# A change to a kernel

A Trainium2 kernel in raw Bass. Each change is traced through the code before it is run; then its result is given, and at the end why.

## The inputs

From the reference program:

~~~python
kernel_name = 'mk_adaln_ffn_d1_seqx_r4_5651e8'
_drawn_inputs = setup_inputs
def setup_inputs(seed: int=0):
    np.random.seed(seed)
    _w = jnp.asarray
    def _rec_inputs():
        import jax
        import jax.numpy as jnp
        _rk = jax.random.key(seed)
        x = 7.22e-05 + 1 * jax.random.normal(jax.random.fold_in(_rk, 1), (8, 512, 256), jnp.float32)
        _lenS = 512 - jax.random.randint(jax.random.fold_in(_rk, 7), (8,), 0, max(1, 512 // 4) + 1, jnp.int32)
        _lenS2 = 512 - jax.random.randint(jax.random.fold_in(_rk, 8), (8,), 0, max(1, 512 // 4) + 1, jnp.int32)
        cond_2048 = 0.997298 + 0.498944 * jax.random.normal(jax.random.fold_in(_rk, 11), (8, 512), jnp.float32)
        return (x, cond_2048)
    x, cond_2048 = _rec_inputs()
    def _L0_cond_setup():
        import jax, jax.numpy as jnp
        import numpy as np
        EPS_IN = 1e-05
        EPS_DM = 1e-08
        def _dcoef(weight, style):
            return jax.lax.rsqrt(jnp.einsum('oi,bi->bo', jnp.square(weight), jnp.square(style)) + EPS_DM)
        key = jax.random.key(seed)
        ks = jax.random.split(key, 7)
        B, S, H = (8, 256, 256)
        lim = 1.0 / np.sqrt(H)
        u = lambda k, shp: jax.random.uniform(k, shp, jnp.float32, -lim, lim)
        return {'x': jax.random.normal(ks[0], (B, S, H), jnp.float32), 'q_weight': u(ks[1], (H, H)), 'k_weight': u(ks[2], (H, H)), 'v_weight': u(ks[3], (H, H)), 'w_weight': u(ks[4], (H, H)), 'u_weight': u(ks[5], (H, H)), 'styles': jax.random.normal(ks[6], (B, 2 * H), jnp.float32) * 0.5 + 1.0, 'num_heads': 16}
    _L0_cond_all = _L0_cond_setup()
    _L0_cond_in = {k: v for k, v in _L0_cond_all.items() if k in ('q_weight', 'k_weight', 'v_weight', 'w_weight', 'u_weight')}
    del _L0_cond_all
    def _L0_ffn_setup():
        import jax, jax.numpy as jnp
        import numpy as np
        INT8_MAX = 127.0
        def _absmax_scale(x, axes):
            amax = jnp.max(jnp.abs(x), axis=axes, keepdims=True)
            return jnp.maximum(amax, 1e-12) / INT8_MAX
        key = jax.random.key(seed)
        k1, k2 = jax.random.split(key)
        lhs = jax.random.normal(k1, (4, 2048, 256), dtype=jnp.float32)
        rhs = jax.random.normal(k2, (256, 256), dtype=jnp.float32)
        return {'lhs': lhs, 'rhs': rhs}
    _L0_ffn_all = _L0_ffn_setup()
    _L0_ffn_in = {k: v for k, v in _L0_ffn_all.items() if k in ('rhs',)}
    del _L0_ffn_all
    return {'x': x, 'cond_2048': cond_2048, 'L0_cond_q_weight': _L0_cond_in['q_weight'], 'L0_cond_k_weight': _L0_cond_in['k_weight'], 'L0_cond_v_weight': _L0_cond_in['v_weight'], 'L0_cond_w_weight': _L0_cond_in['w_weight'], 'L0_cond_u_weight': _L0_cond_in['u_weight'], 'L0_ffn_rhs': _L0_ffn_in['rhs']}
def setup_inputs(seed=0):
    import zlib
    import numpy as np
    out = dict(_drawn_inputs(seed))
    spreads = {}
    factors = {}
    for name, (base, spread) in spreads.items():
        noise = np.random.default_rng([zlib.crc32(name.encode()), seed]).standard_normal(out[name].shape)
        drawn = base * np.exp(spread * noise) if base else spread * noise
        out[name] = jnp.asarray(drawn.astype(out[name].dtype))
    for name, factor in factors.items():
        out[name] = (out[name] * factor).astype(out[name].dtype)
    return out
~~~

## The kernel

This version passes the check below. Parts that the changes do not touch are left out, as marked.

~~~python
from contextlib import ExitStack
import concourse.bass as bass
from concourse import mybir
F32 = mybir.dt.float32
F32R = mybir.dt.float32r
BF16 = mybir.dt.bfloat16
I32 = mybir.dt.int32
ALU = mybir.AluOpType
ACT = mybir.ActivationFunctionType
AX = mybir.AxisListType
P = 128
INT8_MAX = 127.0
BF16_ONES = 0x803F80 / 2.0 ** 23
MAGIC = 1.5 * 2.0 ** 23
EPS_NORM, EPS_DEMOD, EPS_AMAX = 1e-5, 1e-8, 1e-12
SAFE_SCORE = 60.0
Q_PARTS = (0, 0, 0, 1, 1, 2)
K_PARTS = (2, 0, 1, 1, 0, 0)
UPPER_BITS = -4096
PART_PRODUCTS = ((0, 0), (0, 1), (1, 0))
WQ, WK, WV, WW, WU = range(5)
class Tally:
    def __init__(self, sem):
        self.sem, self.base, self.count = sem, 0, 0
    def value(self):
        return self.base + self.count
    def loop(self, index, per_turn):
        self.start, self.per_turn = self.value(), per_turn
        self.base, self.count = index * per_turn + self.start, 0
    def end_loop(self, turns):
        assert self.count == self.per_turn, (self.count, self.per_turn)
        self.base, self.count = self.start + turns * self.per_turn, 0
def adaln_ffn_kernel(nc, x, cond, wq, wk, wv, ww, wu, rhs, out):
    B, S, H = x.shape
    NH, D = 16, H // 16
    KT = S // P
    HC = H // P
    G = NH // 4
    HG = P // D
    NB = len(Q_PARTS)
    BIAS = NB * D
    ROWS = BIAS + 3
    DV = 32
    ROUNDS = G * KT
    UNITS = 2 * ROUNDS
    SETUP_USES, ROW_USES, RHS_USES, A_USES, Z_USES = 7, 2, 3, 12, 12
    STEP_USES = A_USES + Z_USES
    NW = 3
    M_USES = NH * KT + 1
    STACK = 2 * NB * 16
    no_shift_dram = nc.dram_tensor("no_shift_dram", (3, NH, S), BF16).ap()
    rows_dram = nc.dram_tensor("rows_dram", (B, 3, H), F32).ap()
    ctx = ExitStack()
    with ctx:
        def sb(name, shape, dt=F32):
            return ctx.enter_context(nc.sbuf_tensor(name, shape, dt))
        def sem(name):
            return ctx.enter_context(nc.semaphore(name))
# ... lines 59 to 99 left out
        k_stack = sb("k_stack", [P, 2, NH, S], BF16)
        row_max = sb("row_max", [P, KT, NH])
        shift = sb("shift", [NH, 3, S], BF16)
        shift_rest = sb("shift_rest", [NH, S])
        probs = sb("probs", [P, 2, 4, S])
        o_t = sb("o_t", [P, G, S])
        setup = q_stack[:, 1, :, :].rearrange("p h t -> p (h t)").bitcast(F32)
        w_nat = setup[:, 0:5 * HC * H].rearrange("p (m c i) -> p m c i", m=5, c=HC)
        rhs_nat = setup[:, 5 * HC * H:6 * HC * H].rearrange("p (c o) -> p c o", c=HC)
        rhs_t = setup[:, 6 * HC * H:7 * HC * H].rearrange("p (c o) -> p c o", c=HC)
        rhs_diag = setup[:, 7 * HC * H:7 * HC * H + HC * P].rearrange("p (c o) -> p c o", c=HC)
        probs_flat = probs[:, :, :, :].rearrange("p r j t -> p (r j t)")
        w_sq = probs_flat[:, 0:5 * HC * H].rearrange("p (m c i) -> p m c i", m=5, c=HC)
        no_shift = probs_flat[0:NH, 5 * HC * H:5 * HC * H + 3 * S // 2]
        cond_nat = probs_flat[0:B, 5 * HC * H + 3 * S // 2:5 * HC * H + 3 * S // 2 + 2 * H]
        qkv_t = o_t[:, :, :].rearrange("p g t -> p (g t)")[:, 0:3 * HC * H].rearrange(
            "p (m c o) -> p m c o", m=3, c=HC)
        w_t = [qkv_t[:, m, :, :] for m in range(3)] + [w_out_t[:, m, :, :] for m in range(2)]
        inv_den = sb("inv_den", [P, KT, NH])
        o_nat = sb("o_nat", [P, KT, H])
        o_t2 = sb("o_t2", [P, HC, S])
        amax = sb("amax", [P, KT])
        y_scale = sb("y_scale", [P, KT])
        y_inv = sb("y_inv", [P, KT])
        y_q = o_nat
        demod_rows = o_nat[:, :, :].rearrange("p k h -> p (k h)")[0:B, 0:3 * H].rearrange(
            "b (m o) -> b m o", m=3)
        y_qt = sb("y_qt", [P, HC, S], BF16)
        res = rest[:, 2:4, :].rearrange("p n t -> p (n t)").rearrange("p (k h) -> p k h", k=KT)
        x_res = sb("x_res", [P, KT, H])
        scores = ctx.enter_context(nc.psum_tensor("scores", [P, 4, S], F32))
        o_acc = ctx.enter_context(nc.psum_tensor("o_acc", [P, S], F32))
        work = ctx.enter_context(nc.psum_tensor("work", [P, NW, S], F32))
        w_loaded = [sem(f"w_loaded{m}") for m in range(5)]
        rhs_loaded, wv_loaded, cond_loaded = sem("rhs_loaded"), sem("wv_loaded"), sem("cond_loaded")
        rows_stored, rows_loaded, style_loaded = sem("rows_stored"), sem("rows_loaded"), sem("style_loaded")
        x_loaded, res_loaded, pool_stored = sem("x_loaded"), sem("res_loaded"), sem("pool_stored")
        stack_loaded = [sem(f"stack_loaded{g}") for g in range(HC)]
        shift_loaded = sem("shift_loaded")
        pool_setup, const_ready = sem("pool_setup"), sem("const_ready")
        demod_summed, root_ready, demod_ready = sem("demod_summed"), sem("root_ready"), sem("demod_ready")
        wt_ready, w_sq_ready, rhs_ready, ones_ready = sem("wt_ready"), sem("w_sq_ready"), sem("rhs_ready"), sem("ones_ready")
        cols_ready, demod_rows_ready = sem("cols_ready"), sem("demod_rows_ready")
        work_ready, work_freed = sem("work_ready"), sem("work_freed")
        col_ready, xs_ready, wvs_ready, wd_ready = sem("col_ready"), sem("xs_ready"), sem("wvs_ready"), sem("wd_ready")
        var_ready, rstd_ready, xn_ready, xt_ready = sem("var_ready"), sem("rstd_ready"), sem("xn_ready"), sem("xt_ready")
        hi_ready, mid_ready, low_ready = sem("hi_ready"), sem("mid_ready"), sem("low_ready")
        squares_ready, norms_summed, norms_ready = sem("squares_ready"), sem("norms_summed"), sem("norms_ready")
        flag_ready, fold_ready, v_ready = sem("flag_ready"), sem("fold_ready"), sem("v_ready")
        m_ready, m_freed = sem("m_ready"), sem("m_freed")
        shift_ready, last_stored = sem("shift_ready"), sem("last_stored")
        k_split, inverse_ready, demod_step = sem("k_split"), sem("inverse_ready"), sem("demod_step")
        st_ready, exp_done, pv_done, o_saved = sem("st_ready"), sem("exp_done"), sem("pv_done"), sem("o_saved")
        on_ready, ot_ready, yq_ready, yqt_ready = sem("on_ready"), sem("ot_ready"), sem("yq_ready"), sem("yqt_ready")
        res_ready, res_added = sem("res_ready"), sem("res_added")
        dve_step = sem("dve_step")
        spare = sem("spare")
        FULL = ([("on", q) for q in range(KT)] + [("ot", i) for i in range(2)] + [("xt", c) for c in range(HC)]
                + [("rows", n) for n in range(ROW_USES)] + [("rhs", n) for n in range(RHS_USES)]
                + [("y", 0), ("y", 1), ("q", 0), ("k", 0), ("q", 1), ("fold", 0), ("k", 1), ("v", 0), ("bound", 0)]
                + [("v", k) for k in range(1, KT)] + [("yqt", i) for i in range(2)] + [("ffn", 0), ("ffn", 1)])
        A_KINDS = ("xt", "fold", "q", "k", "bound", "v")
        assert len(FULL) == STEP_USES + ROW_USES + RHS_USES
        def uses(has_a, has_z, prologue=False):
            def kept(kind):
                own = {"rows": prologue, "rhs": not prologue and not has_z}
                return own[kind] if kind in own else has_a if kind in A_KINDS else has_z
            return {u: n for n, u in enumerate([u for u in FULL if kept(u[0])])}
        def uses_before(t):
            return t * STEP_USES + (FIRST_STEP + A_USES + RHS_USES - STEP_USES)
        FIRST_STEP = SETUP_USES + A_USES + ROW_USES
        PAIRS = (B - 2) // 2
        def run_steps(eng, step, tally=None, per_turn=0):
            step(None, 0, has_a=True, has_z=False, base=SETUP_USES, bank=SETUP_USES, prologue=True)
            step(0, 0, has_a=True, has_z=False, base=FIRST_STEP, bank=FIRST_STEP)
            with eng.Fori(0, PAIRS) as pair:
                if tally is not None:
                    tally.loop(pair, per_turn)
                for odd in range(2):
                    t = pair * 2 + (1 + odd)
                    step(t, (1 + odd) % 2, has_a=True, has_z=True, base=uses_before(t), bank=uses_before(1 + odd))
            if tally is not None:
                tally.end_loop(PAIRS)
            step(B - 1, (B - 1) % 2, has_a=False, has_z=True, base=uses_before(B - 1), bank=uses_before(B - 1))
        LAST_Z = uses_before(B - 1) + Z_USES
        block = ctx.enter_context(nc.Block())
        @block.sync
        def _(sp):
            def load_x(a):
                sp.dma_start(x_sb[:, :, :], x[a].rearrange("(k p) h -> p k h", p=P)).then_inc(x_loaded, 16)
                sp.dma_start(rows[:, 0, :], cond[a, 0:H].partition_broadcast(P)).then_inc(style_loaded, 16)
            def load_rows(a):
                sp.dma_start(rows[:, 1:4, :], rows_dram[a].partition_broadcast(P)).then_inc(rows_loaded, 16)
# ... lines 193 to 204 left out
            def wait(semaphore, value):
                sp.wait_ge(semaphore, value)
                sp.sem_inc(spare, 1)
            def step(t, par, has_a, has_z, base, bank, prologue=False):
                a = 0 if prologue else t + 1
                pa = 0 if prologue else 1 - par
                if has_a:
                    if not prologue:
                        wait(v_ready, a * KT)
                        wait(wd_ready, a)
                        if has_z:
                            wait(xt_ready, a * 2)
                            load_x(a)
                        load_rows(a)
                if has_z:
                    z = t - 1
                    wait(res_added, z * 2 + 2)
                    sp.dma_start(x_res[:, :, :], x[z].rearrange("(k p) h -> p k h", p=P)).then_inc(res_loaded, 16)
                if has_a:
                    if not prologue and not (isinstance(t, int) and t == 0):
                        wait(exp_done, t * UNITS)
                    for n in range(4):
# ... lines 227 to 257 left out
        def _(pool):
# ... lines 259 to 274 left out
            def demodulation():
# ... lines 276 to 298 left out
                pool.wait_ge(cols_ready, 2)
            def step(t, par, has_a, has_z, base, bank, prologue=False):
                at = uses(has_a, has_z, prologue)
                a = 0 if prologue else t + 1
                pa = 0 if prologue else 1 - par
                if has_a:
                    pool.wait_ge(var_ready, a + 1)
                    nc.gpsimd.tensor_tensor(rstd[:, :], var_eps[:, :], half[:, :].broadcast_to([P, KT]), ALU.pow).then_inc(rstd_ready, 1)
                    if prologue:
                        demodulation()
                    if not prologue:
                        pool.wait_ge(flag_ready, a)
                        pool.wait_ge(low_ready, a * 4)
                    nc.gpsimd.tensor_copy(col_now[:, :], cols[:, a, :]).then_inc(col_ready, 1)
                    pool.wait_ge(col_ready, a + 1)
                    pool.wait_ge(wv_loaded, 16)
                    if not prologue:
                        pool.wait_ge(fold_ready, a)
                    pool.sem_inc(spare, 1)
                    for c in range(HC):
                        last = nc.gpsimd.tensor_scalar(wv_scaled[:, c, :], wv_nat[:, c, :], col_now[:, 2 + c:3 + c],
                                                       None, ALU.mult)
                    last.then_inc(wvs_ready, 1)
                    for n in range(4):
                        pool.wait_ge(mid_ready, a * 4 + (n + 1))
# ... lines 324 to 328 left out
                    for c in range(HC):
                        last = nc.gpsimd.tensor_tensor(w_demod[:, pa, c, :], w_t[WW][:, c, :], rows[:, 2, :], ALU.mult)
                    last.then_inc(wd_ready, 1)
                if has_z:
                    add_residual(t - 1)
                    store(t - 1)
            def add_residual(z):
                pool.wait_ge(res_loaded, z * 16 + 16)
                for i in range(2):
                    two = slice(2 * i, 2 * i + 2)
                    pool.wait_ge(res_ready, z * 2 + (i + 1))
                    nc.gpsimd.tensor_tensor(res[:, two, :], res[:, two, :], x_res[:, two, :], ALU.add
                                            ).then_inc(res_added, 1)
            def store(z):
                pool.wait_ge(res_added, z * 2 + 4)
                pool.sem_inc(spare, 1)
                nc.gpsimd.dma_start(out[z].rearrange("(k p) h -> p k h", p=P), res[:, :, :]).then_inc(pool_stored, 16)
# ... lines 346 to 348 left out
        def _(act):
# ... lines 350 to 358 left out
            def high_part(a, n, base, bank, at, prologue):
                use = at[("k" if n % 2 else "q", n // 2)]
                act.wait_ge(work_ready, base + (use + 1))
                if n % 2 == 0:
                    act.wait_ge(col_ready, a + 1)
                if not prologue:
                    act.wait_ge(stack_loaded[n // 2], a * STACK)
                scale = col_now[:, n // 2:n // 2 + 1] if n % 2 == 0 else 1.0
                nc.scalar.activation(parts[:, n, 0, :], work[:, (bank + use) % NW, :], ACT.Copy,
                                     scale=scale).then_inc(hi_ready, 1)
            def save_o(t, g):
                act.wait_ge(pv_done, t * ROUNDS + KT * (g + 1))
                nc.scalar.activation(o_t[:, g, :], o_acc[:, :], ACT.Copy).then_inc(o_saved, 1)
            def step(t, par, has_a, has_z, base, bank, prologue=False):
                at = uses(has_a, has_z, prologue)
                if prologue:
                    for n in range(4):
                        high_part(0, n, base, bank, at, True)
                    return
                for r in range(ROUNDS):
                    for u in (2 * r, 2 * r + 1):
                        act.wait_ge(st_ready, t * UNITS + (u + 1))
                        if u % 2 == 0 and (r >= 2 or has_z):
                            act.wait_ge(pv_done, t * ROUNDS + (r - 1))
                        pair = 2 * (u % 2)
                        nc.scalar.activation(probs[:, r % 2, pair:pair + 2, :], scores[:, pair:pair + 2, :],
                                             ACT.Exp).then_inc(exp_done, 1)
                    if r % KT == 0 and r > 0:
                        save_o(t, r // KT - 1)
                    if r == 0 and has_z:
                        save_o(t - 1, G - 1)
                    if has_a and 7 <= r <= 10:
                        high_part(t + 1, r - 7, base, bank, at, False)
            run_steps(act, step)
            save_o(B - 1, G - 1)
        @block.vector
        def _(dve):
            chain = Tally(dve_step)
            def link(instruction):
                instruction.then_inc(dve_step, 1)
                chain.count += 1
                dve.wait_ge(dve_step, chain.value())
            def use_wait(n):
                dve.wait_ge(work_ready, n + 1)
            def bank_of(n):
                return work[:, n % NW, :]
            def split(hi, lo, value):
                top = upper[:, :] if len(hi.shape) == 2 else upper[:, :].rearrange("p (c o) -> p c o", c=HC)
                link(nc.vector.tensor_scalar(top.bitcast(I32), value.bitcast(I32), UPPER_BITS, None, ALU.bitwise_and))
                nc.vector.tensor_copy(hi, top)
                link(nc.vector.tensor_tensor(lo, value, top, ALU.subtract))
            def modulate_and_measure(a):
                dve.wait_ge(x_loaded, a * 16 + 16)
                dve.wait_ge(style_loaded, a * 16 + 16)
                link(nc.vector.tensor_tensor(x_sb[:, :, :], x_sb[:, :, :],
                                             rows[:, 0, :].unsqueeze(1).broadcast_to([P, KT, H]), ALU.mult))
                dve.sem_inc(xs_ready, 1)
                for k in range(KT):
                    last = nc.vector.bn_stats(stats[:, k, :], x_sb[:, k, :])
                link(last)
                dve.sem_inc(spare, 1)
                for k in range(KT):
                    last = nc.vector.bn_aggr(mv[:, k, :], stats[:, k, :])
                link(last)
                nc.vector.tensor_scalar(var_eps[:, :], mv[:, :, 1], EPS_NORM, None, ALU.add).then_inc(var_ready, 1)
            def normalise_x(a):
                dve.wait_ge(rstd_ready, a + 1)
                for k in range(KT):
                    last = nc.vector.tensor_scalar(x_sb[:, k, :], x_sb[:, k, :], mv[:, k, 0:1], rstd[:, k:k + 1],
                                                   ALU.subtract, ALU.mult)
                last.then_inc(xn_ready, 1)
            def demodulation_rows(ready):
                link(nc.vector.tensor_copy(demod_rows[:, 0:2, :],
                                           ready("rows", 0)[0:B, :].rearrange("b (m o) -> b m o", m=2)))
                dve.sem_inc(work_freed, 1)
                link(nc.vector.tensor_copy(demod_rows[:, 2, :], ready("rows", 1)[0:B, 0:H]))
                dve.sem_inc(work_freed, 1)
                dve.sem_inc(demod_rows_ready, 1)
            def right_operand(ready):
                link(nc.vector.tensor_copy(rhs_t[:, :, :], ready("rhs", 0).rearrange("p (c k) -> p c k", c=HC)))
                dve.sem_inc(work_freed, 1)
                link(nc.vector.tensor_reduce(rhs_amax[:, :], rhs_t[:, :, :], AX.X, ALU.max, apply_absolute_value=True))
                link(nc.vector.tensor_scalar(rhs_scale[:, :], rhs_amax[:, :], EPS_AMAX, 1.0 / INT8_MAX, ALU.max, ALU.mult))
                link(nc.vector.reciprocal(rhs_inv[:, :], rhs_scale[:, :]))
                for c in range(HC):
                    link(nc.vector.tensor_scalar(rhs_t[:, c, :], rhs_t[:, c, :], rhs_inv[:, c:c + 1], -INT8_MAX,
                                                 ALU.mult, ALU.max))
                link(nc.vector.tensor_scalar(rhs_t[:, :, :], rhs_t[:, :, :], INT8_MAX, MAGIC, ALU.min, ALU.add))
                dve.wait_ge(const_ready, 2)
                for c in range(HC):
                    last = nc.vector.tensor_scalar(rhs_diag[:, c, :], ident[:, :], rhs_scale[:, c:c + 1], None, ALU.mult)
                last.then_inc(rhs_ready, 1)
                nc.vector.tensor_scalar(rhs_q[:, :, :], ready("rhs", 1).rearrange("p (c o) -> p c o", c=HC), MAGIC, None,
                                        ALU.subtract).then_inc(work_freed, 1)
                nc.vector.tensor_copy(rhs_scale_row[:, :], ready("rhs", 2)[:, 0:H]).then_inc(work_freed, 1)
            link(nc.vector.memset(head_ones[:, :], 0.0))
            dve.wait_ge(const_ready, 2)
            with nc.allow_low_precision("sums of zeros and one 1"):
                link(nc.vector.tensor_reduce(head_ones[:, 0:HG], ident[:, :].rearrange("p (d h) -> p h d", h=HG), AX.X,
                                             ALU.add))
            use_wait(0)
            link(nc.vector.tensor_copy(cond_t[:, :, :], bank_of(0)[:, 0:2 * HC * B].rearrange("p (c b) -> p c b", b=B)))
            dve.sem_inc(work_freed, 1)
            link(nc.vector.tensor_tensor(cond_sq[:, :, :], cond_t[:, :, :], cond_t[:, :, :], ALU.mult))
            for m in range(5):
                use_wait(1 + m)
                dst = w_t[m].rearrange("p c o -> p (c o)")
                src = bank_of(1 + m)
                if m in (WQ, WK):
                    dst = dst.rearrange("p (k d h) -> p k d h", d=D, h=HG)
                    src = src.rearrange("p (k h d) -> p k d h", d=D, h=HG)
                nc.vector.tensor_copy(dst, src).then_inc(wt_ready, 1)
                dve.wait_ge(wt_ready, m + 1)
                dve.sem_inc(work_freed, 1)
            modulate_and_measure(0)
            split(qk_w[:, 0, WQ, :, :], qk_w[:, 1, WQ, :, :], w_t[WQ])
            normalise_x(0)
            use_wait(6)
            link(nc.vector.tensor_scalar(demod_sum[:, :, :],
                                         bank_of(6)[:, 0:5 * HC * B].rearrange("p (c b) -> p c b", b=B),
                                         EPS_DEMOD, None, ALU.add))
            dve.sem_inc(work_freed, 1)
            dve.sem_inc(demod_summed, 1)
            dve.wait_ge(root_ready, 1)
            nc.vector.reciprocal(demod[:, :, :], demod[:, :, :]).then_inc(inverse_ready, 1)
            def step(t, par, has_a, has_z, base, bank, prologue=False):
                at = uses(has_a, has_z, prologue)
                a = 0 if prologue else t + 1
                pa = 0 if prologue else 1 - par
                pz = 1 - par
                def ready(kind, n):
                    use = at[(kind, n)]
                    dve.wait_ge(work_ready, base + (use + 1))
                    return work[:, (bank + use) % NW, :]
                def v_and_skip(k):
                    both = ready("v", k)
                    nc.vector.tensor_tensor(v_aug[:, pa, k, :, 0:D], both[:, 0:H].rearrange("p (h d) -> p h d", d=D),
                                            rows[:, 1, :].rearrange("p (h d) -> p h d", d=D), ALU.mult)
                    nc.vector.tensor_tensor(skip[:, pa, k, :], both[:, H:2 * H], rows[:, 3, :], ALU.mult
                                            ).then_inc(v_ready, 1)
                    dve.wait_ge(v_ready, a * KT + (k + 1))
                    dve.sem_inc(work_freed, 1)
                if has_a and not prologue:
                    modulate_and_measure(a)
                if has_z:
                    z_normalise(ready)
                if has_a and not prologue:
                    normalise_x(a)
                if has_z:
                    z_features(ready)
                if has_a:
                    for c in range(HC):
                        split(x_t[:, 0, c, :], x_t[:, 1, c, :], ready("xt", c))
                        dve.sem_inc(work_freed, 1)
                        dve.sem_inc(xt_ready, 1)
                if not prologue and not has_z:
                    right_operand(ready)
                if prologue:
                    split(qk_w[:, 0, WK, :, :], qk_w[:, 1, WK, :, :], w_t[WK])
                    dve.sem_inc(k_split, 1)
                    demodulation_rows(ready)
                    split(vs_w[:, 0, :, 0:H], vs_w[:, 1, :, 0:H], w_t[WV])
                if has_z:
                    z_quantise(ready, pz)
                if has_a:
                    if not prologue:
                        dve.wait_ge(low_ready, a * 4)
                    if has_z:
                        dve.wait_ge(pool_stored, t * 16)
                    for n in range(4):
                        g = n // 2
                        if n == 3:
                            bank_fold = ready("fold", 0).rearrange("p (c o) -> p c o", c=HC)
                            split(vs_w[:, 0, :, H:2 * H], vs_w[:, 1, :, H:2 * H], bank_fold)
                            dve.sem_inc(work_freed, 1)
                            dve.sem_inc(fold_ready, 1)
                        bank_qk = ready("k" if n % 2 else "q", g)
                        dve.wait_ge(hi_ready, a * 4 + (n + 1))
                        if n % 2:
                            link(nc.vector.tensor_tensor(rest[:, n, :], bank_qk, parts[:, n, 0, :], ALU.subtract))
                        else:
                            dve.wait_ge(col_ready, a + 1)
                            link(nc.vector.scalar_tensor_tensor(rest[:, n, :], bank_qk, col_now[:, g:g + 1],
                                                                parts[:, n, 0, :], ALU.mult, ALU.subtract))
                        dve.sem_inc(work_freed, 1)
                        nc.vector.tensor_copy(parts[:, n, 1, :], rest[:, n, :]).then_inc(mid_ready, 1)
                        last = nc.vector.tensor_tensor(squares[:, n, :], parts[:, n, 0, :], parts[:, n, 0, :], ALU.mult)
                    last.then_inc(squares_ready, 1)
                    dve.wait_ge(rows_loaded, a * 16 + 16)
                    v_and_skip(0)
                    ready_bound = at[("bound", 0)]
                    norms = work[:, (bank + ready_bound) % NW, :]
                    dve.wait_ge(norms_summed, a + 1)
                    nc.vector.reduce_max(norm_max[:, :], norms, AX.X).then_inc(norms_ready, 1)
                    link(nc.vector.tensor_copy(norm_row[:, :], ready("bound", 0)[0:1, 0:P]))
                    dve.sem_inc(work_freed, 1)
                    by_group = norm_row[:, :].rearrange("o (g w) -> o g w", g=HC)
                    link(nc.vector.tensor_tensor(norm_prod[:, :, :], by_group[:, :, 0:HG], by_group[:, :, 32:32 + HG],
                                                 ALU.mult))
                    link(nc.vector.tensor_reduce(bound[:, :], norm_prod[:, :, :], AX.XY, ALU.max))
                    if not prologue:
                        dve.wait_ge(m_ready, a * M_USES)
                        dve.wait_ge(shift_loaded, a * 48)
                    nc.vector.tensor_scalar(flag[:, :], bound[:, :], SAFE_SCORE * SAFE_SCORE, None, ALU.is_le
                                            ).then_inc(flag_ready, 1)
                    for k in range(1, KT):
                        v_and_skip(k)
                    row_shift(a)
                if has_z:
                    if has_a:
                        dve.wait_ge(low_ready, a * 4 + 4)
                    z_product(t - 1, ready)
            def row_shift(a):
                dve.wait_ge(flag_ready, a + 1)
                dve.sem_inc(spare, 1)
                small = dve.value_load(flag[0:1, 0:1], min_val=0, max_val=1)
                with dve.If(small == 1):
                    dve.sem_inc(m_freed, M_USES)
                with dve.Else():
                    for k in range(KT):
                        for h in range(NH):
                            n = k * NH + h
                            dve.wait_ge(m_ready, a * M_USES + (n + 1))
                            nc.vector.reduce_max(row_max[:, k, h:h + 1], work[:, n % NW, :], AX.X).then_inc(m_freed, 1)
                    dve.wait_ge(m_ready, a * M_USES + M_USES)
                    m_t = work[0:NH, 0, :]
                    nc.vector.tensor_scalar(shift[:, 0, :], m_t, -1.0, None, ALU.mult)
                    dve.drain()
                    nc.vector.scalar_tensor_tensor(shift_rest[:, :], m_t, -1.0, shift[:, 0, :], ALU.mult, ALU.subtract)
                    dve.drain()
                    nc.vector.tensor_copy(shift[:, 1, :], shift_rest[:, :])
                    dve.drain()
                    nc.vector.tensor_tensor(shift[:, 2, :], shift_rest[:, :], shift[:, 1, :], ALU.subtract
                                            ).then_inc(m_freed, 1)
                    dve.wait_ge(m_freed, a * M_USES + M_USES)
                    dve.sem_inc(spare, 1)
                dve.sem_inc(shift_ready, 1)
            def z_normalise(ready):
                for q in range(KT):
                    o = ready("on", q).rearrange("p (h e) -> p h e", e=DV)
                    link(nc.vector.reciprocal(inv_den[:, q, :], o[:, :, D]))
                    link(nc.vector.tensor_tensor(o_nat[:, q, :].rearrange("p (h d) -> p h d", d=D), o[:, :, 0:D],
                                                 inv_den[:, q, :].unsqueeze(2).broadcast_to([P, NH, D]), ALU.mult))
                    dve.sem_inc(on_ready, 1)
                    dve.sem_inc(work_freed, 1)
            def z_features(ready):
                for i in range(2):
                    link(nc.vector.tensor_copy(o_t2[:, :, 2 * i * P:2 * (i + 1) * P],
                                               ready("ot", i).rearrange("p (c t) -> p c t", c=HC)))
                    dve.sem_inc(ot_ready, 1)
                    dve.sem_inc(work_freed, 1)
            def z_quantise(ready, pz):
# ... lines 611 to 647 left out
            def ready(kind, n):
                use = at[(kind, n)]
                dve.wait_ge(work_ready, LAST_Z + use + 1)
                return work[:, (LAST_Z + use) % NW, :]
            z_normalise(ready)
            z_features(ready)
# ... lines 654 to 656 left out
        def _(pe):
            def transpose(dst, src, rows=P):
                return nc.tensor.transpose(dst, src, ident[0:rows, 0:rows])
            def claim(n):
                if n >= NW:
                    pe.wait_ge(work_freed, n - NW + 1)
                return work[:, n % NW, :]
            pe.wait_ge(const_ready, 2)
            pe.wait_ge(cond_loaded, 16)
# ... lines 666 to 687 left out
            def keep_clock():
                for _ in range(4):
                    nc.tensor.matmul(scores[:, 0, 0:P], ones[:, :], ident[:, :], start=True, stop=True)
            def step(t, par, has_a, has_z, base, bank, prologue=False):
                at = uses(has_a, has_z, prologue)
                a = 0 if prologue else t + 1
                pa = 0 if prologue else 1 - par
                def claimed(kind, n):
                    use = at[(kind, n)]
                    pe.wait_ge(work_freed, base + (use - NW + 1))
                    return work[:, (bank + use) % NW, :]
                fills = {}
                if has_z:
                    fills |= z_fills(t - 1, 1 - par, claimed)
                if has_a:
                    fills |= a_fills(a, pa, claimed, base + (at[("v", KT - 1)] + 1), prologue)
                if prologue:
                    demodulation_rows(claimed, fills)
                    for r in sorted(fills):
                        fills[r]()
                    return
                if not has_z:
                    fills[2] = fills.pop(4)
                    fills |= right_operand_fills(claimed)
                for r in range(ROUNDS):
                    scores_of(t, par, r, has_z)
                    if r > 0:
                        values_of(t, par, r - 1, has_z)
                    elif has_z:
                        values_of(t - 1, 1 - par, ROUNDS - 1, True)
                    if r in fills:
                        fills[r]()
            def demodulation_rows(claimed, fills):
                fills.pop(4)()
                pe.wait_ge(demod_ready, 1)
                for n, ms in enumerate(((WV, WW), (WU,))):
                    bank = claimed("rows", n)
                    for i, m in enumerate(ms):
                        for g in range(HC):
                            last = transpose(bank[0:B, i * H + g * P:i * H + (g + 1) * P], demod[:, m * HC + g, :])
                    last.then_inc(work_ready, 1)
                keep_clock()
            def right_operand_fills(claimed):
                def features_on_free():
                    pe.wait_ge(rhs_loaded, 16)
                    bank = claimed("rhs", 0)
                    for kc in range(HC):
                        for c in range(HC):
                            last = transpose(bank[:, c * H + kc * P:c * H + (kc + 1) * P],
                                             rhs_nat[:, kc, c * P:(c + 1) * P])
                    last.then_inc(work_ready, 1)
                def rounded_back():
                    pe.wait_ge(rhs_ready, 1)
                    bank = claimed("rhs", 1)
                    for c in range(HC):
                        for kc in range(HC):
                            last = transpose(bank[:, kc * H + c * P:kc * H + (c + 1) * P],
                                             rhs_t[:, c, kc * P:(kc + 1) * P])
                    last.then_inc(work_ready, 1)
                    bank = claimed("rhs", 2)
                    for c in range(HC):
                        last = nc.tensor.matmul(bank[:, c * P:(c + 1) * P], ones[:, :], rhs_diag[:, c, :],
                                                start=True, stop=True)
                    last.then_inc(work_ready, 1)
                return {3: features_on_free, 5: rounded_back}
            def scores_of(t, par, r, later):
                g, kt = r // KT, r % KT
                if r == 0:
                    pe.wait_ge(shift_loaded, t * 48 + 48)
                if r % (ROUNDS // HC) == 0:
                    pe.wait_ge(stack_loaded[r // (ROUNDS // HC)], t * STACK + STACK)
                for u in (2 * r, 2 * r + 1):
                    if later or u >= 2:
                        pe.wait_ge(exp_done, t * UNITS + (u - 1))
                    for i in range(2):
                        j = 2 * (u % 2) + i
                        h = 4 * g + j
                        last = nc.tensor.matmul(scores[:, j, :], k_stack[0:ROWS, par, h, kt * P:(kt + 1) * P],
                                                q_stack[0:ROWS, par, h, :], start=True, stop=True)
                    last.then_inc(st_ready, 1)
            def values_of(t, par, r, later):
                g, kt = r // KT, r % KT
                if r == 0:
                    pe.wait_ge(v_ready, t * KT + KT)
                if kt == 0 and (later or g > 0):
                    pe.wait_ge(o_saved, t * G + g)
                pe.wait_ge(exp_done, t * UNITS + 2 * (r + 1))
                for j in range(4):
                    last = nc.tensor.matmul(o_acc[DV * j:DV * (j + 1), :], v_aug[:, par, kt, 4 * g + j, :],
                                            probs[:, r % 2, j, :], start=(kt == 0), stop=(kt == KT - 1))
                last.then_inc(pv_done, 1)
            def a_fills(a, pa, claimed, uses_done, prologue):
                def x_transposed():
                    pe.wait_ge(xn_ready, a + 1)
                    for c in range(HC):
                        bank = claimed("xt", c)
                        for k in range(KT):
                            last = transpose(bank[:, k * P:(k + 1) * P], x_sb[:, k, c * P:(c + 1) * P])
                        last.then_inc(work_ready, 1)
                def projected(kind, g):
                    if kind == "q" and g == 0:
                        pe.wait_ge(xt_ready, a * 2 + 2)
                    bank = claimed(kind, g)
                    if prologue and kind == "k" and g == 0:
                        pe.wait_ge(k_split, 1)
                    m = WQ if kind == "q" else WK
                    operands = [(qk_w[:, i, m, c, g * P:(g + 1) * P], x_t[:, j, c, :])
                                for c in range(HC) for i, j in PART_PRODUCTS]
                    for n, (lhs, right) in enumerate(operands):
                        last = nc.tensor.matmul(bank, lhs, right, start=(n == 0), stop=(n == len(operands) - 1))
                    last.then_inc(work_ready, 1)
                def skip_matrix():
                    pe.wait_ge(wvs_ready, a + 1)
                    bank = claimed("fold", 0)
                    for hc in range(HC):
                        for c in range(HC):
                            last = nc.tensor.matmul(bank[:, hc * H:(hc + 1) * H], wv_scaled[:, c, hc * P:(hc + 1) * P],
                                                    w_t[WU][:, c, :], start=(c == 0), stop=(c == HC - 1))
                    last.then_inc(work_ready, 1)
                def values(k, done=True):
                    if k == 0:
                        pe.wait_ge(fold_ready, a + 1)
                    bank = claimed("v", k)
                    operands = [(x_t[:, i, c, k * P:(k + 1) * P], vs_w[:, j, c, :])
                                for c in range(HC) for i, j in PART_PRODUCTS]
                    for n, (lhs, right) in enumerate(operands):
                        last = nc.tensor.matmul(bank, lhs, right, start=(n == 0), stop=(n == len(operands) - 1))
                    if done:
                        last.then_inc(work_ready, 1)
                def norms_and_values():
                    pe.wait_ge(squares_ready, a + 1)
                    norms = claimed("bound", 0)
                    for n in range(4):
                        last = nc.tensor.matmul(norms[32 * n:32 * (n + 1), :], head_ones[:, :], squares[:, n, :],
                                                start=True, stop=True)
                    last.then_inc(norms_summed, 1)
                    values(1, done=False)
                    pe.wait_ge(norms_ready, a + 1)
                    last = transpose(norms[0:1, 0:P], norm_max[:, :])
                    last.then_inc(work_ready, 2)
                def values_and_maxima():
                    values(2)
                    values(3)
                    row_maxima(a, pa, uses_done)
                return {4: x_transposed, 7: lambda: projected("q", 0), 8: lambda: projected("k", 0),
                        9: lambda: projected("q", 1), 10: lambda: [skip_matrix(), projected("k", 1)],
                        11: lambda: values(0), 12: norms_and_values, 13: values_and_maxima}
# ... lines 835 to 857 left out
            def z_fills(z, pz, claimed):
                def transpose_pair(bank, src, i):
                    for c in range(HC):
                        for k in range(2):
                            last = transpose(bank[:, (2 * c + k) * P:(2 * c + k + 1) * P],
                                             src[:, 2 * i + k, c * P:(c + 1) * P])
                    last.then_inc(work_ready, 1)
                def to_natural(q):
                    if q == 0:
                        pe.wait_ge(o_saved, z * G + G)
                    bank = claimed("on", q)
                    for g in range(G):
                        last = transpose(bank[:, g * P:(g + 1) * P], o_t[:, g, q * P:(q + 1) * P])
                    last.then_inc(work_ready, 1)
                def to_features():
                    for i in range(2):
                        pe.wait_ge(on_ready, z * KT + 2 * (i + 1))
                        transpose_pair(claimed("ot", i), o_nat, i)
                def projected(i):
                    pe.wait_ge(ot_ready, z * 2 + (i + 1))
                    if i == 0:
                        pe.wait_ge(wd_ready, z + 1)
                    bank = claimed("y", i)
                    for k in range(2):
                        tok = slice((2 * i + k) * P, (2 * i + k + 1) * P)
                        operands = [(o_t2[:, c, tok], w_demod[:, pz, c, :]) for c in range(HC)]
                        for n, (lhs, right) in enumerate(operands):
                            last = nc.tensor.matmul(bank[:, k * H:(k + 1) * H], lhs, right, start=(n == 0),
                                                    stop=(n == len(operands) - 1))
                    last.then_inc(work_ready, 1)
                def quantised_transposed():
                    for i in range(2):
                        pe.wait_ge(yq_ready, z * 2 + (i + 1))
                        transpose_pair(claimed("yqt", i), y_q, i)
                def int_product(i):
                    pe.wait_ge(yqt_ready, z * 2 + (i + 1))
                    bank = claimed("ffn", i)
                    for k in range(2):
                        tok = slice((2 * i + k) * P, (2 * i + k + 1) * P)
                        for c in range(HC):
                            last = nc.tensor.matmul(bank[:, k * H:(k + 1) * H], y_qt[:, c, tok], rhs_q[:, c, :],
                                                    start=(c == 0), stop=(c == HC - 1))
                    last.then_inc(work_ready, 1)
                def pair(f, i, j):
                    def both():
                        f(i)
                        f(j)
                    return both
                return {1: pair(to_natural, 0, 1), 2: pair(to_natural, 2, 3), 3: to_features,
                        5: lambda: projected(0), 6: lambda: projected(1), 14: quantised_transposed,
                        15: pair(int_product, 0, 1)}
# ... lines 909 to 914 left out
DVE_LINKS = 80
_INS = ['x', 'cond_2048', 'L0_cond_q_weight', 'L0_cond_k_weight', 'L0_cond_v_weight', 'L0_cond_w_weight',
        'L0_cond_u_weight', 'L0_ffn_rhs']
def kernel(**inputs):
# ... lines 919 to 924 left out
    for name in _INS:
        a = _np.ascontiguousarray(inputs[name])
        arrays[f"in_{name}_dram"] = a
        args.append(nc.dram_tensor(f"in_{name}_dram", a.shape, _mybir.dt.from_np(a.dtype), kind="ExternalInput").ap())
    shape = inputs['x'].shape
    o = nc.dram_tensor("out_0_dram", shape, _mybir.dt.float32, kind="ExternalOutput").ap()
    adaln_ffn_kernel(nc, *args, o)
    r = _run(nc, [arrays], core_ids=[0])
    return r.results[0]["out_0_dram"]
~~~

## The check

Each version is built for the chip and then run in the instruction-level simulator with its race detector on. The run must end, and the outputs must be finite and agree with the reference within bounds. A version can fail by a data race, a semaphore race, a deadlock, NaN or inf, wrong values, a read of memory that it has not written, or a refusal by the build. The simulator fills memory that was never written with NaN and refuses most reads of bytes that still belong to an earlier tile. The race detector takes semaphore waits and drains, with what follows from them, as order. Queue order serves between TensorE's matmuls and transposes, except in the row-tile case below; on another engine it does not order a compute instruction's write after an earlier compute instruction's read, whatever the distance. It also counts as data races, when nothing orders them, two engines on one PSUM bank and 32-partition quadrant, reads included; two matmuls from different row tiles of one tiling mode into one bank and quadrant; and two Pool instructions in which different Q7 cores both read or both write the same 16 partitions, the cores being counted from each operand's start partition. A wait on an engine's compute instruction covers its earlier compute instructions. Most reads of SBUF or PSUM bytes last written under another tensor's name are refused, padding included.

## Change 1, to the kernel above

~~~diff
--- before.py
+++ after.py
@@ -141,7 +141,7 @@
         wt_ready, w_sq_ready, rhs_ready, ones_ready = sem("wt_ready"), sem("w_sq_ready"), sem("rhs_ready"), sem("ones_ready")
         cols_ready, demod_rows_ready = sem("cols_ready"), sem("demod_rows_ready")
         work_ready, work_freed = sem("work_ready"), sem("work_freed")
-        col_ready, xs_ready, wvs_ready, wd_ready = sem("col_ready"), sem("xs_ready"), sem("wvs_ready"), sem("wd_ready")
+        col_ready, wvs_ready, wd_ready = sem("col_ready"), sem("wvs_ready"), sem("wd_ready")
         var_ready, rstd_ready, xn_ready, xt_ready = sem("var_ready"), sem("rstd_ready"), sem("xn_ready"), sem("xt_ready")
         hi_ready, mid_ready, low_ready = sem("hi_ready"), sem("mid_ready"), sem("low_ready")
         squares_ready, norms_summed, norms_ready = sem("squares_ready"), sem("norms_summed"), sem("norms_ready")
@@ -407,12 +407,12 @@
                 link(nc.vector.tensor_scalar(top.bitcast(I32), value.bitcast(I32), UPPER_BITS, None, ALU.bitwise_and))
                 nc.vector.tensor_copy(hi, top)
                 link(nc.vector.tensor_tensor(lo, value, top, ALU.subtract))
-            def modulate_and_measure(a):
+            def modulate(a):
                 dve.wait_ge(x_loaded, a * 16 + 16)
                 dve.wait_ge(style_loaded, a * 16 + 16)
                 link(nc.vector.tensor_tensor(x_sb[:, :, :], x_sb[:, :, :],
                                              rows[:, 0, :].unsqueeze(1).broadcast_to([P, KT, H]), ALU.mult))
-                dve.sem_inc(xs_ready, 1)
+            def measure():
                 for k in range(KT):
                     last = nc.vector.bn_stats(stats[:, k, :], x_sb[:, k, :])
                 link(last)
@@ -470,7 +470,8 @@
                 nc.vector.tensor_copy(dst, src).then_inc(wt_ready, 1)
                 dve.wait_ge(wt_ready, m + 1)
                 dve.sem_inc(work_freed, 1)
-            modulate_and_measure(0)
+            modulate(0)
+            measure()
             split(qk_w[:, 0, WQ, :, :], qk_w[:, 1, WQ, :, :], w_t[WQ])
             normalise_x(0)
             use_wait(6)
@@ -498,8 +499,9 @@
                                             ).then_inc(v_ready, 1)
                     dve.wait_ge(v_ready, a * KT + (k + 1))
                     dve.sem_inc(work_freed, 1)
-                if has_a and not prologue:
-                    modulate_and_measure(a)
+                if has_a and has_z:
+                    modulate(a)
+                    measure()
                 if has_z:
                     z_normalise(ready)
                 if has_a and not prologue:
@@ -563,6 +565,9 @@
                                             ).then_inc(flag_ready, 1)
                     for k in range(1, KT):
                         v_and_skip(k)
+                    if prologue:
+                        modulate(1)
+                        measure()
                     row_shift(a)
                 if has_z:
                     if has_a:
@@ -749,7 +754,7 @@
                         last = nc.tensor.matmul(bank[:, c * P:(c + 1) * P], ones[:, :], rhs_diag[:, c, :],
                                                 start=True, stop=True)
                     last.then_inc(work_ready, 1)
-                return {3: features_on_free, 5: rounded_back}
+                return {3: features_on_free, 6: rounded_back}
             def scores_of(t, par, r, later):
                 g, kt = r // KT, r % KT
                 if r == 0:
~~~

### Trace

1. The diff in order.
- Semaphore `xs_ready` goes from the declarations.
- `modulate_and_measure(a)` becomes `modulate(a)` (x_sb, rows[:, 0], x_loaded, style_loaded) and `measure()` (stats, mv, var_eps, var_ready). The increment of `xs_ready` goes.
- The setup call for sample 0 becomes the two calls.
- The call in `step` is now under `has_a and has_z`, so step 0 no longer makes it.
- The prologue gains `modulate(1)` and `measure()` between the last `v_and_skip(k)` and `row_shift(0)`.
- `rounded_back` moves from round 6's predecessor, round 5, to round 6 (rhs_t, rhs_diag, work banks).

2. Does anything still wait on `xs_ready`? The printed queues name it only in the declaration and the removed `dve.sem_inc(xs_ready, 1)`. The printed order for a reload of x_sb is `wait(xt_ready, a * 2)` before `load_x(a)`. For a = 2 that is xt_ready 4, which follows both x_t splits of sample 1, so the modulation of sample 1 and its read of rows[:, 0] are long complete. Some SP and Pool lines are left out, and no use there can be assumed.

3. Is each sample measured exactly once? Setup makes sample 0. The prologue makes sample 1. Step 0 has has_z False and makes none. The loop makes t = 1..6, samples 2..7. The last step has has_a False. The totals are 8 modulations and var_ready 8, and `normalise_x` also runs for samples 0..7. Pool waits `var_ready, a + 1`, at 1, 2, ..., 8, so the counts agree.

4. Does the link count stay right? `modulate` has one link and `measure` two, so a loop turn still contains three per odd step and the `per_turn` total is unaffected. The three extra links of the prologue are emitted before the Fori, where `chain.base` is 0 and count is absolute. Step 0 loses the same three. The start value taken by `tally.loop` is therefore the same as before. Neither branch of `row_shift` contains a link, so the conditional does not disturb the count.

5. Does `modulate(1)` overwrite x_sb that PE still reads for sample 0? The first obstacle is its own wait, `x_loaded` 32 and `style_loaded` 32. The DMA behind that increment is the one that overwrites sample 0. DVE itself reaches this place after both `ready("xt", c)` waits, which come from the last transposes out of x_sb. So the in-place multiply is ordered after PE's reads and, through x_loaded, after the new data. The issue of `load_x(1)` lies in left-out SP lines; its order against PE is the same as before this change.

6. Can the early wait for x_loaded 32 hang? DVE now holds `row_shift(0)`, and with it `shift_ready` 1, until sample 1 has arrived. A cycle would need SP to put `load_x(1)` behind a wait for shift_ready, or behind something that PE gives only after m_freed. The printed SP step excludes it from step 0: `if has_z:` guards `load_x(a)`, so sample 1 is requested during the prologue. Its natural condition, xt_ready 2, comes from DVE well before `modulate(1)`. v_ready 4 has also been reached by then. The exact line is left out and cannot be placed relative to the shift transfer; the printed lines show no cycle, but this remains the main uncertainty.

7. Are stats, mv and var_eps free for sample 1? The old stats are read by `bn_aggr`, which ends in `link(last)`, so DVE waited for it. The old mv is read by `normalise_x(0)`, whose instructions precede many links, among them the x_t splits; a wait on a later DVE instruction covers them. var_eps was read by Pool's power for sample 0, whose `rstd_ready` 1 was awaited in `normalise_x(0)`. These three old readers are finished by waits, not merely by queue position.

8. Does Pool overwrite rstd too early? Its step for a = 1 waits for var_ready 2, which now comes in the prologue. That increment belongs to a DVE instruction later than all four `normalise_x(0)` reads of rstd, so the wait covers them. The new rstd value is then held until `normalise_x(1)` waits `rstd_ready` 2 in step 0. Nothing measures again until sample 2, in step 1, after `normalise_x(1)`; that later write of mv follows the links of sample 1's splits.

9. Are rows intact between the calls? `load_rows(1)` writes rows[:, 1:4] and waits v_ready 4, after the last v_and_skip. `modulate(1)` reads rows[:, 0] only, bytes disjoint from that DMA. Row 0 for sample 2 comes with load_x(2), behind xt_ready 4.

10. Does the product x_sb stay untouched until `normalise_x(1)`? `row_shift` touches flag, row_max, shift, shift_rest and work, not x_sb. The modulation ends in a link, the measurements likewise, so the later in-place normalisation reads finished bytes. PE reads x_sb only after xn_ready 2.

11. Does round 6 break the use order of the work banks? In step 0 the fills are 2 (xt 0, 1), 3 (rhs 0), 6 (rhs 1, 2), 7 (q 0). FULL lists xt, rhs, then q, so claims are still in increasing order. No other fill has key 6 there, since z_fills is absent.

12. Is rhs_t, which lies in q_stack[:, 1], overwritten before round 6? The projected rows of the q and k stacks for sample 1 derive from projections at rounds 7 to 10. High parts on ACT wait for work_ready of q 0, an increment that PE gives after `rounded_back` in program order, and the Trainium skill states that matmuls complete in program order. Data for the projected rows of the new stack cannot exist before these reads. PE's wait for rhs_ready needs only rhs 0 from round 3 and const_ready, so DVE supplies it.

13. Does ACT stall on the move? At r = 7 it runs both exponentials before `high_part`, and PE issues q 0 in that same round after scores of round 7. Round 6 adds no demand on ACT beyond exponentials already issued.

14. Weighing: the data orders all close by named waits. The riskiest new access is the early multiply of x_sb, closed by `dve.wait_ge(x_loaded, a * 16 + 16)` with a = 1. The residual risk is a hang if SP's unseen request for sample 1 stands behind the shift. The forecast is a pass.

Verdict before the run: it passes the check (chance of passing: 77 in 100).

### Result

The version passed the check.

## Why change 1 passed

A near version deadlocked:

~~~text
DeadlockException: Deadlock detected!
simulate(): machine quiescent with 8 timeline(s) still parked — deadlock:
  Core 0: DVE waits for PE, PE waits for DVE.
  The program has branches, so an instruction said to be still to come may never run.
  Core 0: DVE is stuck at I-1829 (TensorTensor, kernel.py:496): work_ready (Sem128) is 31 and must be >= 32. PE I-4016 (Matmult, kernel.py:664) would add 2, but comes 1 instruction after I-4015, where PE is stuck; 72 more instructions would add to it.
[cut]
~~~

From that version to this one:

~~~diff
--- before.py
+++ after.py
@@ -142,5 +142,5 @@
         cols_ready, demod_rows_ready = sem("cols_ready"), sem("demod_rows_ready")
         work_ready, work_freed = sem("work_ready"), sem("work_freed")
-        col_ready, xs_ready, wvs_ready, wd_ready = sem("col_ready"), sem("xs_ready"), sem("wvs_ready"), sem("wd_ready")
+        col_ready, wvs_ready, wd_ready = sem("col_ready"), sem("wvs_ready"), sem("wd_ready")
         var_ready, rstd_ready, xn_ready, xt_ready = sem("var_ready"), sem("rstd_ready"), sem("xn_ready"), sem("xt_ready")
         hi_ready, mid_ready, low_ready = sem("hi_ready"), sem("mid_ready"), sem("low_ready")
@@ -755,5 +755,5 @@
                                                 start=True, stop=True)
                     last.then_inc(work_ready, 1)
-                return {4: features_on_free, 7: rounded_back}
+                return {3: features_on_free, 6: rounded_back}
             def scores_of(t, par, r, later):
                 g, kt = r // KT, r % KT
~~~

The easiest break was a key clash in the fills of step 0. `a_fills` returns keys 4 and 7 to 13, `fills[2] = fills.pop(4)` moves key 4, and `fills |= right_operand_fills(claimed)` then merges. A Python dict merge lets the right side replace an equal key (a rule of Python). `{3: features_on_free, 6: rounded_back}` uses two free keys, so nothing is lost.

The near version had `{4: features_on_free, 7: rounded_back}`. Key 4 was free after the pop, but key 7 replaced `lambda: projected("q", 0)`, so PE never produced q 0 or its `work_ready` increment.

The count fits. Step 0 starts at base 21. The two xt, three rhs, k 0, q 1, fold, k 1 and v 0 give 31. DVE's `v_and_skip(0)` needs 21 + 10 + 1 = 32, as the message says. The later PE increment of 2 is the transpose with `last.then_inc(work_ready, 2)`. Likely PE stands at `pe.wait_ge(norms_ready, a + 1)` before it, and DVE issues that reduction only after `v_and_skip(0)`. Each then waits for the other.

The removal of the unused `xs_ready` does not bear on this.

The trace in hindsight. Step 11 decided it: "No other fill has key 6 there", and the keys of `a_fills` confirm that.

Step 12 is false in "PE's wait for rhs_ready needs only rhs 0 from round 3 and const_ready". DVE reaches `right_operand` only after `normalise_x(1)`, which waits `rstd_ready` 2, and after both xt splits; PE issues the xt transposes earlier, so nothing blocks.

Step 6 rested on left-out SP lines for the request of sample 1, as it said, and step 2 on left-out lines for `xs_ready`. Step 12 also leaves unseen how the remaining rows of the new stack are filled. The pass settles the hang doubt of steps 6 and 14, and in the simulator the race doubts, only for these inputs and the branches that they take. The chip was not run.

To carry over. When work is moved to another round of a schedule held in a dict and merged with `|=`, list all keys after any pop and check that the new key is not already used, since the merge silently drops the earlier work and its semaphore increment.
